# Pacing of the embedding-row gathers issued from GpSimd in the DLRM tower kernel

A Trainium2 kernel in raw Bass, reviewed for correctness before it was run.

## The reference

~~~python
import numpy as np
import jax
import jax.numpy as jnp
def _softmax(x, axis=-1):
    return jax.nn.softmax(x, axis=axis)
def _gelu(x):
    return jax.nn.gelu(x, approximate=True)
def _silu(x):
    return jax.nn.silu(x)
def _sigmoid(x):
    return jax.nn.sigmoid(x)
def _layernorm(x, axis=-1, eps=1e-05):
    m = jnp.mean(x, axis=axis, keepdims=True)
    v = jnp.var(x, axis=axis, keepdims=True)
    return (x - m) / jnp.sqrt(v + eps)
def _scatter_add(tgt, idx, src, axis=0):
    return tgt.at[idx].add(src)
def _segment_sum(src, seg, n):
    return jax.ops.segment_sum(src, seg, n)
kernel_name = 'mk_dlrm_tower_d1_rec_r8_937e51'
def setup_inputs(seed: int=0):
    np.random.seed(seed)
    _w = jnp.asarray
    def _rec_inputs():
        import jax
        import jax.numpy as jnp
        _tk = jax.random.key(seed)
        ids = jnp.stack([jax.random.randint(jax.random.fold_in(_tk, 200 + f), (512,), 0, v, jnp.int32) for f, v in enumerate([1250, 1000, 1250, 125000, 12500, 1250, 1000, 1000, 12500, 12500, 1000, 1250, 12500, 1000, 12500, 1000, 1000, 1250, 12500, 12500, 1250, 1000, 1000, 12500, 1000, 1000])], axis=1)
        tbl_0 = 0.05 * jax.random.normal(jax.random.fold_in(_tk, 500 + 0), (1250, 128), jnp.float32)
        tbl_1 = 0.05 * jax.random.normal(jax.random.fold_in(_tk, 500 + 1), (1000, 128), jnp.float32)
        tbl_2 = 0.05 * jax.random.normal(jax.random.fold_in(_tk, 500 + 2), (1250, 128), jnp.float32)
        tbl_3 = 0.05 * jax.random.normal(jax.random.fold_in(_tk, 500 + 3), (125000, 128), jnp.float32)
        tbl_4 = 0.05 * jax.random.normal(jax.random.fold_in(_tk, 500 + 4), (12500, 128), jnp.float32)
        tbl_5 = 0.05 * jax.random.normal(jax.random.fold_in(_tk, 500 + 5), (1250, 128), jnp.float32)
        tbl_6 = 0.05 * jax.random.normal(jax.random.fold_in(_tk, 500 + 6), (1000, 128), jnp.float32)
        tbl_7 = 0.05 * jax.random.normal(jax.random.fold_in(_tk, 500 + 7), (1000, 128), jnp.float32)
        tbl_8 = 0.05 * jax.random.normal(jax.random.fold_in(_tk, 500 + 8), (12500, 128), jnp.float32)
        tbl_9 = 0.05 * jax.random.normal(jax.random.fold_in(_tk, 500 + 9), (12500, 128), jnp.float32)
        tbl_10 = 0.05 * jax.random.normal(jax.random.fold_in(_tk, 500 + 10), (1000, 128), jnp.float32)
        tbl_11 = 0.05 * jax.random.normal(jax.random.fold_in(_tk, 500 + 11), (1250, 128), jnp.float32)
        tbl_12 = 0.05 * jax.random.normal(jax.random.fold_in(_tk, 500 + 12), (12500, 128), jnp.float32)
        tbl_13 = 0.05 * jax.random.normal(jax.random.fold_in(_tk, 500 + 13), (1000, 128), jnp.float32)
        tbl_14 = 0.05 * jax.random.normal(jax.random.fold_in(_tk, 500 + 14), (12500, 128), jnp.float32)
        tbl_15 = 0.05 * jax.random.normal(jax.random.fold_in(_tk, 500 + 15), (1000, 128), jnp.float32)
        tbl_16 = 0.05 * jax.random.normal(jax.random.fold_in(_tk, 500 + 16), (1000, 128), jnp.float32)
        tbl_17 = 0.05 * jax.random.normal(jax.random.fold_in(_tk, 500 + 17), (1250, 128), jnp.float32)
        tbl_18 = 0.05 * jax.random.normal(jax.random.fold_in(_tk, 500 + 18), (12500, 128), jnp.float32)
        tbl_19 = 0.05 * jax.random.normal(jax.random.fold_in(_tk, 500 + 19), (12500, 128), jnp.float32)
        tbl_20 = 0.05 * jax.random.normal(jax.random.fold_in(_tk, 500 + 20), (1250, 128), jnp.float32)
        tbl_21 = 0.05 * jax.random.normal(jax.random.fold_in(_tk, 500 + 21), (1000, 128), jnp.float32)
        tbl_22 = 0.05 * jax.random.normal(jax.random.fold_in(_tk, 500 + 22), (1000, 128), jnp.float32)
        tbl_23 = 0.05 * jax.random.normal(jax.random.fold_in(_tk, 500 + 23), (12500, 128), jnp.float32)
        tbl_24 = 0.05 * jax.random.normal(jax.random.fold_in(_tk, 500 + 24), (1000, 128), jnp.float32)
        tbl_25 = 0.05 * jax.random.normal(jax.random.fold_in(_tk, 500 + 25), (1000, 128), jnp.float32)
        _rk = jax.random.fold_in(_tk, 7)
        r_dense_features = -0.000520686 + 1.00062 * jax.random.normal(jax.random.fold_in(_rk, 101), (512, 128), jnp.float32)
        W_top1 = 0.0405887 * jax.random.normal(jax.random.fold_in(_tk, 801), (607, 512), jnp.float32)
        W_top2 = 0.0441942 * jax.random.normal(jax.random.fold_in(_tk, 802), (512, 256), jnp.float32)
        W_top3 = 0.0625 * jax.random.normal(jax.random.fold_in(_tk, 803), (256, 1), jnp.float32)
        b_top1 = jnp.zeros((512,), jnp.float32)
        b_top2 = jnp.zeros((256,), jnp.float32)
        return (r_dense_features, ids, tbl_0, tbl_1, tbl_2, tbl_3, tbl_4, tbl_5, tbl_6, tbl_7, tbl_8, tbl_9, tbl_10, tbl_11, tbl_12, tbl_13, tbl_14, tbl_15, tbl_16, tbl_17, tbl_18, tbl_19, tbl_20, tbl_21, tbl_22, tbl_23, tbl_24, tbl_25, W_top1, b_top1, W_top2, b_top2, W_top3)
    r_dense_features, ids, tbl_0, tbl_1, tbl_2, tbl_3, tbl_4, tbl_5, tbl_6, tbl_7, tbl_8, tbl_9, tbl_10, tbl_11, tbl_12, tbl_13, tbl_14, tbl_15, tbl_16, tbl_17, tbl_18, tbl_19, tbl_20, tbl_21, tbl_22, tbl_23, tbl_24, tbl_25, W_top1, b_top1, W_top2, b_top2, W_top3 = _rec_inputs()
    def _L0_rec_setup():
        import jax, jax.numpy as jnp
        import numpy as np
        NUM_SPARSE = 26
        EMBED_DIM = 128
        BATCH = 2048
        key = jax.random.key(seed)
        k1, k2 = jax.random.split(key)
        dense_features = jax.random.normal(k1, (BATCH, EMBED_DIM), dtype=jnp.float32)
        sparse_features = jax.random.normal(k2, (BATCH, NUM_SPARSE, EMBED_DIM), dtype=jnp.float32)
        return {'dense_features': dense_features, 'sparse_features': sparse_features}
    _L0_rec_all = _L0_rec_setup()
    _L0_rec_in = {k: v for k, v in _L0_rec_all.items() if k in ()}
    del _L0_rec_all
    return {'r_dense_features': r_dense_features, 'ids': ids, 'tbl_0': tbl_0, 'tbl_1': tbl_1, 'tbl_2': tbl_2, 'tbl_3': tbl_3, 'tbl_4': tbl_4, 'tbl_5': tbl_5, 'tbl_6': tbl_6, 'tbl_7': tbl_7, 'tbl_8': tbl_8, 'tbl_9': tbl_9, 'tbl_10': tbl_10, 'tbl_11': tbl_11, 'tbl_12': tbl_12, 'tbl_13': tbl_13, 'tbl_14': tbl_14, 'tbl_15': tbl_15, 'tbl_16': tbl_16, 'tbl_17': tbl_17, 'tbl_18': tbl_18, 'tbl_19': tbl_19, 'tbl_20': tbl_20, 'tbl_21': tbl_21, 'tbl_22': tbl_22, 'tbl_23': tbl_23, 'tbl_24': tbl_24, 'tbl_25': tbl_25, 'W_top1': W_top1, 'b_top1': b_top1, 'W_top2': W_top2, 'b_top2': b_top2, 'W_top3': W_top3}
def reference(r_dense_features, ids, tbl_0, tbl_1, tbl_2, tbl_3, tbl_4, tbl_5, tbl_6, tbl_7, tbl_8, tbl_9, tbl_10, tbl_11, tbl_12, tbl_13, tbl_14, tbl_15, tbl_16, tbl_17, tbl_18, tbl_19, tbl_20, tbl_21, tbl_22, tbl_23, tbl_24, tbl_25, W_top1, b_top1, W_top2, b_top2, W_top3):
    import jax
    import jax.numpy as jnp
    def _L0_rec_ref(dense_features, sparse_features):
        import jax, jax.numpy as jnp
        import numpy as np
        NUM_SPARSE = 26
        EMBED_DIM = 128
        BATCH = 2048
        F = NUM_SPARSE + 1
        combined = jnp.concatenate([dense_features[:, None, :], sparse_features], axis=1)
        interactions = jnp.einsum('bfd,bgd->bfg', combined, combined)
        iu, ju = jnp.triu_indices(F, k=1)
        interactions_flat = interactions[:, iu, ju]
        return jnp.concatenate([dense_features, interactions_flat], axis=1)
    e = jnp.stack([tbl_0[ids[:, 0]], tbl_1[ids[:, 1]], tbl_2[ids[:, 2]], tbl_3[ids[:, 3]], tbl_4[ids[:, 4]], tbl_5[ids[:, 5]], tbl_6[ids[:, 6]], tbl_7[ids[:, 7]], tbl_8[ids[:, 8]], tbl_9[ids[:, 9]], tbl_10[ids[:, 10]], tbl_11[ids[:, 11]], tbl_12[ids[:, 12]], tbl_13[ids[:, 13]], tbl_14[ids[:, 14]], tbl_15[ids[:, 15]], tbl_16[ids[:, 16]], tbl_17[ids[:, 17]], tbl_18[ids[:, 18]], tbl_19[ids[:, 19]], tbl_20[ids[:, 20]], tbl_21[ids[:, 21]], tbl_22[ids[:, 22]], tbl_23[ids[:, 23]], tbl_24[ids[:, 24]], tbl_25[ids[:, 25]]], axis=1)
    z = _L0_rec_ref(r_dense_features, e)
    z = z.reshape(z.shape[0], -1)
    h = jnp.concatenate([z, r_dense_features], axis=1)
    h = jnp.maximum(h @ W_top1 + b_top1, 0.0)
    h = jnp.maximum(h @ W_top2 + b_top2, 0.0)
    y = h @ W_top3
    return y
_drawn_inputs = setup_inputs
def setup_inputs(seed=0):
    import zlib
    import numpy as np
    out = dict(_drawn_inputs(seed))
    spreads = {'b_top1': (0.0, 0.1), 'b_top2': (0.0, 0.1)}
    factors = {}
    for name, (base, spread) in spreads.items():
        noise = np.random.default_rng([zlib.crc32(name.encode()), seed]).standard_normal(out[name].shape)
        drawn = base * np.exp(spread * noise) if base else spread * noise
        out[name] = jnp.asarray(drawn.astype(out[name].dtype))
    for name, factor in factors.items():
        out[name] = (out[name] * factor).astype(out[name].dtype)
    return out
~~~

## The kernel before

This version passed the check below.

~~~python
from contextlib import ExitStack
from itertools import combinations
import numpy as np
import concourse.bass as bass
from concourse import mybir
ALU = mybir.AluOpType
ACT = mybir.ActivationFunctionType
F32 = mybir.dt.float32
F32R = mybir.dt.float32r
I32 = mybir.dt.int32
U32 = mybir.dt.uint32
P = 128
BATCH, DIM, TABLES = 512, 128, 26
TILES = BATCH // P
FEATURES = TABLES + 1
H1, H2 = 512, 256
ROWS = [1250, 1000, 1250, 125000, 12500, 1250, 1000, 1000, 12500, 12500, 1000, 1250, 12500,
        1000, 12500, 1000, 1000, 1250, 12500, 12500, 1250, 1000, 1000, 12500, 1000, 1000]
ONEHOT = [1, 6, 7, 10, 13, 15, 16, 21, 22, 24, 25]
GATHERED = [t for t in range(TABLES) if t not in ONEHOT]
NOH, NG = len(ONEHOT), len(GATHERED)
CHUNKS = 8
PADDED_ROWS = P * CHUNKS
PARTS = 2
SLOT_FEATURE = [1 + t for t in ONEHOT] + [1 + t for t in GATHERED] + [0]
DENSE_SLOT = FEATURES - 1
AGAIN = [DENSE_SLOT] + [DENSE_SLOT - 4 + g for g in range(4)]
SLOTS = FEATURES + len(AGAIN)
VECTORS = 12
SINGLES = FEATURES - 2 * VECTORS
SINGLES_AT = 9
QUADS = P // 4
UNITS = [(0, 8), (8, 8), (16, 8), (24, 8)]
BLOCKS = 3
CLASSES = VECTORS // BLOCKS
SCALAR_MOVES = (2, 3)
GROUP = 4
GROUPS = [list(range(g, min(g + GROUP, NG - GROUP) if g < NG - GROUP else NG)) for g in (NG - GROUP, *range(0, NG - GROUP, GROUP))]
RING = 4
GROUP_BEHIND = {1: 1, 3: 1, 5: 1, 7: 1, 8: 1, 9: 1}
EARLY_GROUPS = sum(GROUP_BEHIND.values())
WARM_UP = 7
HALVES = 2
SPREAD_REGION = {"vector": 0, "scalar": 1}
EARLY_REGION = 1
SCALAR_SPREADS = 2
SCALAR_CHUNKS = 1
FILL = 10
SHORT_RUNS_FROM = 2
LATE_TILE = TILES - 1
def cast_pieces(i):
    return HALVES if i == 0 else 1
def cast_number(i, piece):
    return sum(cast_pieces(k) for k in range(i)) + piece
def vector_of(slot):
    return SINGLES_AT + slot if slot < SINGLES else (slot - SINGLES) // 2
def plan_pairs():
    rows_of = [[f] + [FEATURES + n for n, g in enumerate(AGAIN) if g == f] for f in range(FEATURES)]
    pair_at = {}
    def place(pair, seen):
        for a, b in (pair, pair[::-1]):
            for r in rows_of[a]:
                cell = (r, vector_of(b))
                if cell in seen:
                    continue
                seen.add(cell)
                if cell not in pair_at or place(pair_at[cell][0], seen):
                    pair_at[cell] = (pair, b)
                    return True
        return False
    for pair in combinations(range(FEATURES), 2):
        assert place(pair, set())
    return pair_at
PAIR_AT = plan_pairs()
def plan_steps():
    groups = [("group", t, g) for t in range(TILES) for g in range(len(GROUPS))]
    def take(n):
        out = groups[:n]
        del groups[:n]
        return out
    steps = [("bcast", 0), ("bcast", 1), ("fill",), ("cast", 0, 0), ("mark", 0, 0), ("low", 0, 0), ("cast", 0, 1), ("mark", 0, 1), ("low", 0, 1)]
    steps += [("cast", 1, 0), ("mark", 1, 0), ("low", 1, 0), ("mark", 1, 1)]
    for i in range(NOH):
        n = i + 2
        if n < NOH:
            steps.append(("cast", n, 0))
        steps.append(("onehot", i))
        if i % 2 or i == NOH - 1:
            steps.append(("pair", i // 2))
        if i == NOH - 1:
            steps.append(("pair_rest", i // 2))
        if n < NOH:
            steps += [("bcast", n), ("mark", n, 0), ("low", n, 0), ("mark", n, 1)]
        if i == 0:
            steps.append(("dense",))
        steps += take(GROUP_BEHIND.get(i, 0))
    def gram(t, u):
        return [("gram", t, u)]
    def grams(t):
        return [("gram", t, u) for u in range(len(UNITS))]
    def moves(t, parts=range(4)):
        return [("moves", t, j) for j in parts]
    def layer1(t):
        return [("layer1", t, 0), ("layer1", t, 1)]
    steps += gram(0, 0) + take(1) + gram(0, 1) + take(1) + gram(0, 2) + gram(0, 3) + [("sum",)]
    steps += gram(1, 0) + moves(0, [0, 1]) + gram(1, 1) + moves(0, [2]) + gram(1, 2) + moves(0, [3]) + gram(1, 3)
    steps += moves(1) + layer1(0) + take(4) + [("layer2", 0)] + grams(2)
    steps += take(2) + moves(2) + layer1(1) + take(1) + [("layer2", 1), ("layer1", 2, 0)] + take(1)
    steps += [("group_rest", *steps[-1][1:]), ("layer1", 2, 1)] + grams(3) + moves(3)
    return steps + [("layer2", 2)] + layer1(3) + [("layer2", 3), ("turn",)]
STEPS = plan_steps()
USES = [s for s in STEPS if s[0] in ("onehot", "group", "layer1", "layer2", "turn")]
USE = {s: n for n, s in enumerate(USES)}
LAST_PAIR = ("pair", (NOH - 1) // 2)
LAST_GROUP = ("group", LATE_TILE, len(GROUPS) - 1)
def evicted_by(s):
    if s[0] == "pair_rest":
        return ("vector",)
    if s[0] in ("dense", "pair", "group_rest", "turn"):
        return ("scalar",)
    if s[0] == "group":
        return ("vector",) if s[1] > 1 and s[2] in (0, 2) else ("scalar",)
    if s[0] == "layer1":
        return ("vector",) if s[2] == 1 else ("scalar",)
    return ("vector",) if s[0] == "layer2" else ()
EVICTIONS = {engine: [s for s in STEPS if engine in evicted_by(s)] for engine in ("scalar", "vector")}
def evictions_until(engine, s):
    return EVICTIONS[engine].index(s) + 1
def early_group(s):
    return s[0] == "group" and s[1] * len(GROUPS) + s[2] < EARLY_GROUPS
def plan_banks():
    bank_of, ring = {}, 0
    for s in USES:
        if early_group(s):
            bank_of[s] = ("early", (s[1] * len(GROUPS) + s[2]) % 2)
        else:
            bank_of[s] = ("ring", ring % RING)
            ring += 1
    emptied_by, holder = {}, {}
    for s in USES:
        if bank_of[s] in holder:
            before = holder[bank_of[s]]
            if before[0] == "onehot":
                before = ("pair", before[1] // 2)
            if before in (LAST_PAIR, LAST_GROUP):
                before = (f"{before[0]}_rest", *before[1:])
            emptied_by[s] = before
        holder[bank_of[s]] = s
    return bank_of, emptied_by
BANK_OF, FREED_WITH = plan_banks()
def build(nc, dense_t, dense_qj_t, masks, ids_cols, ids_rows, tables, w_pairs, w_dense_a, w_dense_b, b1, w2, b2, w3, out):
    ctx = ExitStack()
    with ctx:
        def sb(name, shape, dt=F32):
            return ctx.enter_context(nc.sbuf_tensor(name, shape, dt))
        def sem(name):
            return ctx.enter_context(nc.semaphore(name))
        idx = sb("idx", [P, TILES * TABLES], I32)
        ids_in = sb("ids_in", [NOH, BATCH], I32)
        ids_r = sb("ids_r", [NOH, BATCH], F32R)
        pick = sb("pick", [NOH, NOH], F32R)
        row = sb("row", [P, CHUNKS])
        minus_row = sb("minus_row", [P, CHUNKS])
        ident = sb("ident", [P, P])
        warm = sb("warm", [P, 2])
        gath = sb("gath", [P, LATE_TILE, NG, DIM])
        xT = sb("xT", [P, TILES, QUADS, 4, SLOTS])
        table = sb("table", [P, 3, CHUNKS * DIM])
        parts = sb("parts", [P, 2, PARTS, CHUNKS * DIM], F32R)
        distance = sb("distance", [P, 2, BATCH])
        ids_bc = sb("ids_bc", [P, 2, BATCH], I32)
        onehot = sb("onehot", [P, 2, CHUNKS, BATCH], F32R)
        overlaid = sb("overlaid", [P, VECTORS + SINGLES], I32)
        stage = sb("stage", [P, 2, 2, VECTORS, QUADS])
        pairs = sb("pairs", [P, 2, BLOCKS, P])
        wp = sb("wp", [P, BLOCKS, H1])
        wd = sb("wd", [P, 3, H1])
        denseT = sb("denseT", [P, BATCH])
        dense_qj = sb("dense_qj", [P, BATCH])
        b1_sb = sb("b1_sb", [P, H1 // P])
        w2_sb = sb("w2_sb", [P, H1 // P, H2])
        b2_bc = sb("b2_bc", [P, H2])
        w3_bc = sb("w3_bc", [P, H2])
        h1T = sb("h1T", [P, 2, H1 // P, P])
        h2 = sb("h2", [P, H2])
        h2w = sb("h2w", [P, H2])
        y = sb("y", [P, TILES])
        y_rows = sb("y_rows", [TILES, P])
        bank = [ctx.enter_context(nc.psum_tensor(f"bank{i}", [P, 2, 512], F32)) for i in range(RING // 2)]
        gram = [ctx.enter_context(nc.psum_tensor(f"gram{i}", [P, 2, 512], F32)) for i in range(len(UNITS) // 2)]
        idx_loaded = sem("idx_loaded")
        ids_loaded = sem("ids_loaded")
        ids_rounded = sem("ids_rounded")
        pick_ready = sem("pick_ready")
        bcast_full = sem("bcast_full")
        ids_bc_loaded = [sem(f"ids_bc_loaded{i}") for i in range(NOH)]
        table_loaded = [sem(f"table_loaded{i}") for i in range(NOH)]
        denseT_loaded = sem("denseT_loaded")
        dense_qj_loaded = sem("dense_qj_loaded")
        warm_zeroed = sem("warm_zeroed")
        wd_loaded = sem("wd_loaded")
        wp_loaded = sem("wp_loaded")
        b1_loaded = sem("b1_loaded")
        w2_loaded = sem("w2_loaded")
        b2_loaded = sem("b2_loaded")
        w3_loaded = sem("w3_loaded")
        rows_in = [[sem(f"rows_in{p}_{g}") for g in range(len(GROUPS))] for p in range(TILES)]
        last_row_in = [[sem(f"last_row_in{p}_{g}") for g in range(len(GROUPS))] for p in range(TILES)]
        ident_zeroed = sem("ident_zeroed")
        ident_ready = sem("ident_ready")
        row_ready = sem("row_ready")
        minus_row_ready = sem("minus_row_ready")
        odd_overlaid = sem("odd_overlaid")
        wd_summed = sem("wd_summed")
        distance_ready = sem("distance_ready")
        onehots_ready = {"scalar": sem("onehots_by_scalar"), "vector": sem("onehots_by_vector")}
        high_ready = sem("high_ready")
        parts_ready = sem("parts_ready")
        bank_full = sem("bank_full")
        freed = {"scalar": sem("freed_by_scalar"), "vector": sem("freed_by_vector")}
        gram_full = sem("gram_full")
        base_copied = sem("base_copied")
        masks_loaded = sem("masks_loaded")
        staged = sem("staged")
        moved = {"scalar": sem("moved_by_scalar"), "vector": sem("moved_by_vector")}
        h2_biased = sem("h2_biased")
        y_ready = sem("y_ready")
        y_turned = sem("y_turned")
        y_stored = sem("y_stored")
        block = ctx.enter_context(nc.Block())
        def gathered(t, s):
            if t < LATE_TILE:
                return gath[:, t, s, :]
            return table[:, s // CHUNKS, s % CHUNKS * DIM:(s % CHUNKS + 1) * DIM]
        def bank_at(s):
            where, n = BANK_OF[s]
            if where == "ring":
                return bank[n // 2][:, n % 2, :]
            return gram[EARLY_REGION][:, n, :]
        @block.sync
        def _(sp):
            sp.dma_start(idx[:], ids_cols).then_inc(idx_loaded, 16)
            def load_table(i):
                if i >= 3:
                    sp.wait_ge(parts_ready, cast_number(i - 2, 0))
                sp.dma_start(table[:, i % 3, :], tables[ONEHOT[i]].rearrange("(p c) d -> p (c d)", c=CHUNKS)
                             ).then_inc(table_loaded[i], 16)
            def spread_ids(i):
                if i >= SCALAR_SPREADS + 2:
                    sp.wait_ge(onehots_ready["scalar"], HALVES * SCALAR_CHUNKS * (i - 1))
                sp.dma_start(ids_bc[:, i % 2, :], ids_rows[i:i + 1, :].broadcast_to([P, BATCH])
                             ).then_inc(ids_bc_loaded[i], 16)
            load_table(0)
            load_table(1)
            spread_ids(2)
            load_table(2)
            sp.dma_start(dense_qj[:], dense_qj_t).then_inc(dense_qj_loaded, 16)
            for i in range(3, NOH):
                load_table(i)
                spread_ids(i)
            sp.dma_start(denseT[:], dense_t).then_inc(denseT_loaded, 16)
            sp.dma_start(wd[:, 0, :], w_dense_a).then_inc(wd_loaded, 16)
            sp.dma_start(wd[:, 1, :], w_dense_b).then_inc(wd_loaded, 16)
            sp.dma_start(overlaid[:], masks).then_inc(masks_loaded, 16)
            sp.dma_start(wp[:], w_pairs).then_inc(wp_loaded, 16)
            sp.dma_start(b1_sb[:], b1).then_inc(b1_loaded, 16)
            sp.dma_start(w2_sb[:], w2).then_inc(w2_loaded, 16)
            sp.dma_start(b2_bc[:], b2.broadcast_to([P, H2])).then_inc(b2_loaded, 16)
            sp.dma_start(w3_bc[:], w3.broadcast_to([P, H2])).then_inc(w3_loaded, 16)
            sp.wait_ge(y_turned, 1)
            sp.dma_start(out.rearrange("(t p) o -> t (p o)", t=TILES), y_rows[:]).then_inc(y_stored, 16)
            sp.wait_ge(y_stored, 16)
        @block.gpsimd
        def _(pool):
            nc.gpsimd.memset(ident[:], 0.0).then_inc(ident_zeroed, 1)
            pool.wait_ge(ident_zeroed, 1)
            nc.gpsimd.affine_select(out=ident[:], in_=ident[:], compare_op=ALU.not_equal, fill=1.0, base=0,
                                    pattern=[[-1, P]], channel_multiplier=1).then_inc(ident_ready, 1)
            nc.gpsimd.iota(row[:], [[1, CHUNKS]], base=0, channel_multiplier=CHUNKS,
                           allow_small_or_imprecise_dtypes=True).then_inc(row_ready, 1)
            nc.gpsimd.iota(minus_row[:], [[-1, CHUNKS]], base=0, channel_multiplier=-CHUNKS,
                           allow_small_or_imprecise_dtypes=True).then_inc(minus_row_ready, 1)
            pool.wait_ge(idx_loaded, 16)
            for t in range(TILES):
                if t == LATE_TILE:
                    pool.wait_ge(parts_ready, cast_number(NOH, 0))
                for g, group in enumerate(GROUPS):
                    for s in group:
                        landed = last_row_in if s == group[-1] else rows_in
                        nc.gpsimd.indirect_dma_start(
                            gathered(t, s), None, tables[GATHERED[s]],
                            bass.IndirectOffsetOnAxis(
                                idx[:, t * TABLES + GATHERED[s]:t * TABLES + GATHERED[s] + 1].bitcast(U32), 0),
                        ).then_inc(landed[t][g], 16)
                    if t >= SHORT_RUNS_FROM or g % 2:
                        pool.wait_ge(rows_in[t][g], 16 * (len(group) - 1))
        def unit_columns(s, slots, vectors):
            _, t, u = s
            first_quad, quads = UNITS[u]
            return (stage[:, t % 2, :, vectors, first_quad:first_quad + quads],
                    gram[u // 2][:, u % 2, 0:quads * 2 * FEATURES].rearrange("p (q j c) -> p j c q", j=2, c=FEATURES
                                                                             )[:, :, slots, :])
        def overlay_mask(columns, quads):
            n = columns.stop - columns.start
            return overlaid[:, columns].unsqueeze(1).unsqueeze(3).broadcast_to([P, 2, n, quads])
        def bcast_bank(i, engine):
            return gram[SPREAD_REGION[engine]][:, i % 2, :]
        def scalar_ids(i):
            return bcast_bank(i, "scalar") if i < SCALAR_SPREADS else ids_bc[:, i % 2, :]
        def half_chunks(half):
            n = CHUNKS // HALVES
            chunks = list(range(half * n, half * n + n))
            return chunks[:n - SCALAR_CHUNKS], chunks[n - SCALAR_CHUNKS:]
        def cast_columns(i, piece):
            n = CHUNKS * DIM // cast_pieces(i)
            return slice(piece * n, piece * n + n)
        def moves(s, classes):
            _, t, j = s
            for k in classes:
                yield (pairs[32 * k:32 * k + 32, t % 2, :, QUADS * j:QUADS * j + QUADS],
                       stage[32 * j:32 * j + 32, t % 2, j % 2, BLOCKS * k:BLOCKS * k + BLOCKS, :])
        def pair_slots(s, first_tile, tiles):
            first = 2 * s[1]
            both = min(2, NOH - first)
            n = slice(first_tile * P, (first_tile + tiles) * P)
            return (xT[:, first_tile:first_tile + tiles, :, :, first:first + both].rearrange("p t q j s -> p (t q j) s"),
                    bank[s[1] % (RING // 2)][:, 0:both, n].rearrange("p s n -> p n s"))
        def group_slots(s, first_quad, quads):
            _, t, g = s
            n = len(GROUPS[g])
            firsts = [NOH + GROUPS[g][0]]
            if firsts[0] in AGAIN:
                firsts.append(FEATURES + AGAIN.index(firsts[0]))
            for s0 in firsts:
                yield (xT[:, t, first_quad:first_quad + quads, :, s0:s0 + n].rearrange("p q j s -> p (q j) s"),
                       bank_at(s)[:, 0:n * P].rearrange("p (s n) -> p n s", s=n)[:, 4 * first_quad:4 * (first_quad + quads), :])
        def hidden(s):
            _, t, half = s
            for n in range(H1 // P // HALVES):
                c = half * (H1 // P // HALVES) + n
                yield h1T[:, t % 2, c, :], bank_at(s)[:, n * P:(n + 1) * P], b1_sb[:, c:c + 1]
        @block.scalar
        def _(act):
            act.dma_start(ids_in[:], ids_rows).then_inc(ids_loaded, 16)
            act.wait_ge(warm_zeroed, 1)
            nc.scalar.activation(warm[:, 1:2], warm[:, 0:1], ACT.Abs)
            act.wait_ge(minus_row_ready, 1)
            for s in STEPS:
                if s in USE and "scalar" in evicted_by(s):
                    act.wait_ge(bank_full, USE[s] + 1)
                if s[0] == "cast":
                    _, i, piece = s
                    act.wait_ge(table_loaded[i], 16)
                    if i >= 2:
                        act.wait_ge(bank_full, USE[("onehot", i - 2)] + 1)
                    c = cast_columns(i, piece)
                    nc.scalar.copy(parts[:, i % 2, 0, c], table[:, i % 3, c]).then_inc(high_ready, 1)
                elif s[0] == "mark":
                    _, i, half = s
                    if half == 0:
                        if i < SCALAR_SPREADS:
                            act.wait_ge(bcast_full, i + 1)
                        else:
                            act.wait_ge(ids_bc_loaded[i], 16)
                    for k, c in enumerate(half_chunks(half)[1]):
                        n = (HALVES * i + half) * SCALAR_CHUNKS + k
                        if n >= 2:
                            act.wait_ge(onehots_ready["scalar"], n - 1)
                        nc.scalar.activation(distance[:, n % 2, :], scalar_ids(i), ACT.Abs,
                                             bias=minus_row[:, c:c + 1]).then_inc(distance_ready, 1)
                        act.wait_ge(distance_ready, n + 1)
                        nc.scalar.activation(onehot[:, i % 2, c, :], distance[:, n % 2, :], ACT.Relu, bias=1.0,
                                             scale=-1.0).then_inc(onehots_ready["scalar"], 1)
                elif s[0] == "gram":
                    n = len(UNITS) * s[1] + s[2]
                    act.wait_ge(gram_full, n + 1)
                    t, u = s[1:]
                    if t >= 2 and u == 0:
                        act.wait_ge(moved["vector"], t - 1)
                    dst, src = unit_columns(s, slice(SINGLES, FEATURES, 2), slice(0, VECTORS))
                    nc.scalar.copy(dst, src).then_inc(base_copied, 1)
                elif s[0] == "moves":
                    _, t, j = s
                    if j == 0:
                        if t >= 2:
                            act.wait_ge(bank_full, USE[("layer1", t - 2, 1)] + 1)
                        act.wait_ge(staged, len(UNITS) * (t + 1))
                    for dst, src in moves(s, SCALAR_MOVES):
                        last = nc.scalar.copy(dst, src)
                    if j == 3:
                        last.then_inc(moved["scalar"], 1)
                elif s[0] == "layer1" and "scalar" in evicted_by(s):
                    if s == ("layer1", 0, 0):
                        act.wait_ge(b1_loaded, 16)
                    if s[1] >= 2:
                        act.wait_ge(bank_full, USE[("layer2", s[1] - 2)] + 1)
                    for dst, src, bias in hidden(s):
                        last = nc.scalar.activation(dst, src, ACT.Relu, bias=bias)
                    last.then_inc(freed["scalar"], 1)
                elif s[0] == "turn":
                    nc.scalar.copy(y_rows[:], bank_at(s)[0:TILES, 0:P]).then_inc(y_turned, 1)
                elif s[0] == "dense":
                    act.wait_ge(dense_qj_loaded, 16)
                    nc.scalar.copy(xT[:, :, :, :, DENSE_SLOT:DENSE_SLOT + 2].rearrange("p t q j s -> p (t q j) s"),
                                   dense_qj[:].unsqueeze(2).broadcast_to([P, BATCH, 2])).then_inc(freed["scalar"], 1)
                elif s[0] == "pair":
                    act.wait_ge(bank_full, USE[("onehot", min(2 * s[1] + 1, NOH - 1))] + 1)
                    dst, src = pair_slots(s, 0, TILES // 2 if s == LAST_PAIR else TILES)
                    nc.scalar.copy(dst, src).then_inc(freed["scalar"], 1)
                elif s[0] == "group" and "scalar" in evicted_by(s):
                    for dst, src in group_slots(s, 0, QUADS // 2 if s == LAST_GROUP else QUADS):
                        last = nc.scalar.copy(dst, src)
                    last.then_inc(freed["scalar"], 1)
                elif s[0] == "group_rest":
                    for dst, src in group_slots(LAST_GROUP, QUADS // 2, QUADS // 2):
                        last = nc.scalar.copy(dst, src)
                    last.then_inc(freed["scalar"], 1)
        @block.vector
        def _(dve):
            nc.vector.memset(warm[:], 0.0).then_inc(warm_zeroed, 1)
            dve.wait_ge(ident_ready, 1)
            nc.vector.tensor_copy(pick[:], ident[0:NOH, 0:NOH]).then_inc(pick_ready, 1)
            dve.wait_ge(ids_loaded, 16)
            nc.vector.tensor_copy(ids_r[:], ids_in[:]).then_inc(ids_rounded, 1)
            dve.wait_ge(row_ready, 1)
            for s in STEPS:
                if s in USE and "vector" in evicted_by(s):
                    dve.wait_ge(bank_full, USE[s] + 1)
                if s[0] == "low":
                    _, i, piece = s
                    dve.wait_ge(high_ready, cast_number(i, piece) + 1)
                    c = cast_columns(i, piece)
                    nc.vector.tensor_tensor(parts[:, i % 2, 1, c], table[:, i % 3, c],
                                            parts[:, i % 2, 0, c].bitcast(F32), ALU.subtract).then_inc(parts_ready, 1)
                elif s[0] == "mark":
                    _, i, half = s
                    if half == 0:
                        dve.wait_ge(bcast_full, i + 1)
                    chunks = half_chunks(half)[0]
                    c = slice(chunks[0], chunks[-1] + 1)
                    nc.vector.tensor_tensor(
                        onehot[:, i % 2, c, :],
                        bcast_bank(i, "vector").unsqueeze(1).broadcast_to([P, len(chunks), BATCH]),
                        row[:, c].unsqueeze(2).broadcast_to([P, len(chunks), BATCH]), ALU.is_equal
                    ).then_inc(onehots_ready["vector"], 1)
                elif s[0] == "gram":
                    n = len(UNITS) * s[1] + s[2]
                    if n == 0:
                        dve.wait_ge(masks_loaded, 16)
                    t, u = s[1:]
                    dve.wait_ge(base_copied, n + 1)
                    quads = UNITS[u][1]
                    dst, src = unit_columns(s, slice(SINGLES + 1, FEATURES, 2), slice(0, VECTORS))
                    nc.vector.copy_predicated(dst, overlay_mask(slice(0, VECTORS), quads), src).then_inc(odd_overlaid, 1)
                    dve.wait_ge(odd_overlaid, n + 1)
                    dst, src = unit_columns(s, slice(0, SINGLES), slice(SINGLES_AT, SINGLES_AT + SINGLES))
                    nc.vector.copy_predicated(dst, overlay_mask(slice(VECTORS, VECTORS + SINGLES), quads), src
                                              ).then_inc(staged, 1)
                elif s[0] == "moves":
                    _, t, j = s
                    if j == 0:
                        if t >= 2:
                            dve.wait_ge(bank_full, USE[("layer1", t - 2, 1)] + 1)
                        dve.wait_ge(staged, len(UNITS) * (t + 1))
                    for dst, src in moves(s, [k for k in range(CLASSES) if k not in SCALAR_MOVES]):
                        last = nc.vector.tensor_copy(dst, src)
                    if j == 3:
                        last.then_inc(moved["vector"], 1)
                elif s[0] == "layer1" and "vector" in evicted_by(s):
                    if s == ("layer1", 0, 1):
                        dve.wait_ge(b1_loaded, 16)
                    if s[1] >= 2:
                        dve.wait_ge(bank_full, USE[("layer2", s[1] - 2)] + 1)
                    for dst, src, bias in hidden(s):
                        last = nc.vector.tensor_scalar(dst, src, bias, 0.0, ALU.add, ALU.max)
                    last.then_inc(freed["vector"], 1)
                elif s[0] == "layer2":
                    t = s[1]
                    if t == 0:
                        dve.wait_ge(b2_loaded, 16)
                        dve.wait_ge(w3_loaded, 16)
                    else:
                        dve.wait_ge(y_ready, t)
                    nc.vector.tensor_tensor(h2[:], bank_at(s)[:, 0:H2], b2_bc[:], ALU.add
                                            ).then_inc(freed["vector"], 1)
                    dve.wait_ge(freed["vector"], evictions_until("vector", s))
                    nc.vector.scalar_tensor_tensor(out=h2w[:], in0=h2[:], scalar=0.0, in1=w3_bc[:], op0=ALU.max,
                                                   op1=ALU.mult, accum_out=y[:, t:t + 1]).then_inc(y_ready, 1)
                elif s[0] == "pair_rest":
                    dve.wait_ge(freed["scalar"], evictions_until("scalar", LAST_PAIR))
                    dst, src = pair_slots(LAST_PAIR, TILES // 2, TILES // 2)
                    nc.vector.tensor_copy(dst, src).then_inc(freed["vector"], 1)
                elif s[0] == "group" and "vector" in evicted_by(s):
                    for dst, src in group_slots(s, 0, QUADS):
                        last = nc.vector.tensor_copy(dst, src)
                    last.then_inc(freed["vector"], 1)
                elif s[0] == "sum":
                    dve.wait_ge(wd_loaded, 32)
                    nc.vector.tensor_tensor(wd[:, 2, :], wd[:, 0, :], wd[:, 1, :], ALU.add).then_inc(wd_summed, 1)
        @block.tensor
        def _(pe):
            def wait_evicted(engine, s):
                pe.wait_ge(freed[engine], evictions_until(engine, s))
            def wait_slots(t, u):
                groups = [("group", t, g) for g in range(len(GROUPS))]
                for engine, evictions in EVICTIONS.items():
                    last = [s for s in evictions if s[0] in ("dense", "pair") or s in groups or
                            (s[0] == "pair_rest" and t >= TILES // 2) or
                            (s[0] == "group_rest" and t == LATE_TILE and UNITS[u][0] >= QUADS // 2)]
                    if last:
                        wait_evicted(engine, last[-1])
            pe.wait_ge(ident_ready, 1)
            for _ in range(WARM_UP):
                nc.tensor.transpose(bank[0][:, 0, 0:P], ident[:], ident[:])
            for s in STEPS:
                if s in USE:
                    dst = bank_at(s)
                    if s in FREED_WITH:
                        for engine in evicted_by(FREED_WITH[s]):
                            wait_evicted(engine, FREED_WITH[s])
                if s[0] == "bcast":
                    i = s[1]
                    if i == 0:
                        pe.wait_ge(pick_ready, 1)
                        pe.wait_ge(ids_rounded, 1)
                    for engine in ("vector", "scalar") if i < SCALAR_SPREADS else ("vector",):
                        last = nc.tensor.matmul(bcast_bank(i, engine), pick[:, i:i + 1].broadcast_to([NOH, P]),
                                                ids_r[:], start=True, stop=True)
                    last.then_inc(bcast_full, 1)
                if s[0] == "fill":
                    for _ in range(FILL):
                        nc.tensor.transpose(bank[0][:, 0, 0:P], ident[:], ident[:])
                if s[0] == "onehot":
                    i = s[1]
                    for c in range(CHUNKS):
                        if c % (CHUNKS // HALVES) == 0:
                            half = HALVES * i + c // (CHUNKS // HALVES)
                            pe.wait_ge(onehots_ready["scalar"], SCALAR_CHUNKS * (half + 1))
                            pe.wait_ge(onehots_ready["vector"], half + 1)
                            piece = c // (CHUNKS // HALVES)
                            if piece < cast_pieces(i):
                                pe.wait_ge(parts_ready, cast_number(i, piece) + 1)
                        for part in range(PARTS):
                            last = nc.tensor.matmul(dst, parts[:, i % 2, part, c * DIM:(c + 1) * DIM],
                                                    onehot[:, i % 2, c, :],
                                                    start=(c == 0 and part == 0),
                                                    stop=(c == CHUNKS - 1 and part == PARTS - 1))
                    last.then_inc(bank_full, 1)
                elif s[0] == "group":
                    _, t, g = s
                    pe.wait_ge(rows_in[t][g], 16 * (len(GROUPS[g]) - 1))
                    pe.wait_ge(last_row_in[t][g], 16)
                    for n, slot in enumerate(GROUPS[g]):
                        last = nc.tensor.transpose(dst[:, n * P:(n + 1) * P], gathered(t, slot), ident[:])
                    last.then_inc(bank_full, 1)
                elif s[0] == "gram":
                    _, t, u = s
                    n = len(UNITS) * t + u
                    wait_slots(t, u)
                    first_quad, quads = UNITS[u]
                    if n == 0:
                        wait_evicted("scalar", [s for s in EVICTIONS["scalar"] if early_group(s)][-1])
                    if t >= 1:
                        pe.wait_ge(staged, n - len(UNITS) + 1)
                    for q in range(quads):
                        for half in range(2):
                            items = xT[:, t, first_quad + q, 2 * half:2 * half + 2, :]
                            last = nc.tensor.matmul(
                                gram[u // 2][64 * half:64 * half + 64, u % 2,
                                             q * 2 * FEATURES:(q + 1) * 2 * FEATURES],
                                items, items[:, :, 0:FEATURES], start=True, stop=True)
                    last.then_inc(gram_full, 1)
                elif s[0] == "layer1":
                    _, t, half = s
                    if t == 0:
                        pe.wait_ge(wd_summed, 1)
                        pe.wait_ge(denseT_loaded, 16)
                        pe.wait_ge(wp_loaded, 16)
                    for engine in moved:
                        pe.wait_ge(moved[engine], t + 1)
                    for n in range(H1 // P // HALVES):
                        h = slice((half * (H1 // P // HALVES) + n) * P, (half * (H1 // P // HALVES) + n + 1) * P)
                        to = dst[:, n * P:(n + 1) * P]
                        nc.tensor.matmul(to, wd[:, 2, h], denseT[:, t * P:(t + 1) * P], start=True, stop=False)
                        for r in range(BLOCKS):
                            last = nc.tensor.matmul(to, wp[:, r, h], pairs[:, t % 2, r, :],
                                                    start=False, stop=(r == BLOCKS - 1))
                    last.then_inc(bank_full, 1)
                elif s[0] == "layer2":
                    t = s[1]
                    if t == 0:
                        pe.wait_ge(w2_loaded, 16)
                    for c in range(H1 // P):
                        if c % (H1 // P // HALVES) == 0:
                            half = ("layer1", t, c // (H1 // P // HALVES))
                            wait_evicted(evicted_by(half)[0], half)
                        last = nc.tensor.matmul(dst[:, 0:H2], h1T[:, t % 2, c, :], w2_sb[:, c, :],
                                                start=(c == 0), stop=(c == H1 // P - 1))
                    last.then_inc(bank_full, 1)
                elif s[0] == "turn":
                    pe.wait_ge(y_ready, TILES)
                    nc.tensor.matmul(dst[0:TILES, 0:P], y[:], ident[:], start=True, stop=True).then_inc(bank_full, 1)
def pair_rows():
    first = np.cumsum([0] + [FEATURES - 1 - f for f in range(FEATURES - 1)])
    rows = np.full((P, BLOCKS), -1)
    for (r, m), (pair, _) in PAIR_AT.items():
        lo, hi = sorted(SLOT_FEATURE[slot] for slot in pair)
        rows[32 * (m // BLOCKS) + r, m % BLOCKS] = DIM + first[lo] + hi - lo - 1
    assert sorted(rows[rows >= 0]) == list(range(DIM, DIM + FEATURES * (FEATURES - 1) // 2))
    return rows
def overlay_masks():
    slots = list(range(SINGLES + 1, FEATURES, 2)) + list(range(SINGLES))
    masks = np.zeros((SLOTS, len(slots)), np.int32)
    for (r, m), (_, column) in PAIR_AT.items():
        if column in slots:
            masks[r, slots.index(column)] = 1
    return np.tile(masks, (4, 1))
def kernel(**inputs):
    import concourse.bacc as bacc
    from concourse.bass_utils import run_bass_kernel_spmd
    w1 = np.asarray(inputs["W_top1"])
    ids = np.asarray(inputs["ids"])
    rows = pair_rows()
    w_pairs = np.zeros((P, BLOCKS, H1), w1.dtype)
    w_pairs[rows >= 0] = w1[rows[rows >= 0]]
    arrays = {
        "dense_t": np.asarray(inputs["r_dense_features"]).T,
        "dense_qj": np.asarray(inputs["r_dense_features"]).reshape(TILES, 4, QUADS, DIM).transpose(3, 0, 2, 1
                                                                                              ).reshape(DIM, BATCH),
        "masks": overlay_masks(),
        "ids_cols": ids.reshape(TILES, 4, QUADS, TABLES).transpose(2, 1, 0, 3).reshape(P, TILES * TABLES),
        "ids_rows": ids.T[ONEHOT].reshape(NOH, TILES, 4, QUADS).transpose(0, 1, 3, 2).reshape(NOH, BATCH),
        **{f"tbl_{t}": np.asarray(inputs[f"tbl_{t}"]) for t in GATHERED},
        **{f"tbl_{t}": np.pad(np.asarray(inputs[f"tbl_{t}"]), ((0, PADDED_ROWS - ROWS[t]), (0, 0))) for t in ONEHOT},
        "w_pairs": w_pairs,
        "w_dense_a": w1[:DIM],
        "w_dense_b": w1[-DIM:],
        "b1": np.asarray(inputs["b_top1"]).reshape(H1 // P, P).T,
        "w2": np.asarray(inputs["W_top2"]).reshape(H1 // P, P, H2).transpose(1, 0, 2),
        "b2": np.asarray(inputs["b_top2"]).reshape(1, H2),
        "w3": np.asarray(inputs["W_top3"]).reshape(1, H2),
    }
    arrays = {f"in_{k}": np.ascontiguousarray(v) for k, v in arrays.items()}
    nc = bacc.Bacc("TRN2", target_bir_lowering=False, num_devices=1)
    aps = {k[3:]: nc.dram_tensor(k, v.shape, mybir.dt.from_np(v.dtype), kind="ExternalInput").ap()
           for k, v in arrays.items()}
    out = nc.dram_tensor("out", (BATCH, 1), F32, kind="ExternalOutput").ap()
    build(nc, aps["dense_t"], aps["dense_qj"], aps["masks"], aps["ids_cols"], aps["ids_rows"], [aps[f"tbl_{t}"] for t in range(TABLES)],
          aps["w_pairs"], aps["w_dense_a"], aps["w_dense_b"], aps["b1"], aps["w2"], aps["b2"], aps["w3"], out)
    return run_bass_kernel_spmd(nc, [arrays], core_ids=[0]).results[0]["out"]
~~~

## The change

The kernel gathers 15 of the 26 embedding tables with indirect DMAs from the GpSimd queue, in groups of three or four rows per batch tile. The change paces the first two batch tiles differently. GpSimd now pauses after every group instead of every second one, and goes on as soon as all but two of the group's gathers have landed. The queue should stay steadily fed with shorter bursts, while the later tiles keep their existing pacing.

~~~diff
--- before.py
+++ after.py
@@ -291,10 +291,12 @@
                             gathered(t, s), None, tables[GATHERED[s]],
                             bass.IndirectOffsetOnAxis(
                                 idx[:, t * TABLES + GATHERED[s]:t * TABLES + GATHERED[s] + 1].bitcast(U32), 0),
                         ).then_inc(landed[t][g], 16)
-                    if t >= SHORT_RUNS_FROM or g % 2:
+                    if t >= SHORT_RUNS_FROM:
                         pool.wait_ge(rows_in[t][g], 16 * (len(group) - 1))
+                    else:
+                        pool.wait_ge(rows_in[t][g], 16 * (len(group) - 2))
         def unit_columns(s, slots, vectors):
             _, t, u = s
             first_quad, quads = UNITS[u]
             return (stage[:, t % 2, :, vectors, first_quad:first_quad + quads],
~~~

## The check

The check is the build for the chip, then a run in the instruction-level simulator with its race detector on. The run must end, and the outputs must be finite and agree with the reference within bounds. The ways it can end:

A. it passes
B. a data race: two accesses to the same memory (SBUF, PSUM or DRAM) that nothing orders, a PSUM bank conflict among them
C. a semaphore race: a wait that different increments can meet, or an increment or clear that is not ordered with a wait and can change what the wait sees
D. deadlock or hang: instructions wait on each other for ever, whether the build finds the cycle, the simulator stops, or the run times out
E. NaN or inf turns up in an output or on the way
F. wrong values: finite, but they differ from the reference by more than the check allows
G. a read of memory that was never written or still holds another tile's data, or an access out of bounds
H. the build refuses the kernel: no space, an operand or instruction that the hardware rules do not allow, or a check of the builder such as low-precision accumulation
I. the chip stops the program with an error

## The review, before the run

Only GpSimd's waits change, so the questions are what they count, what they ordered, and whether anything relied on them.

**Counts.** `NG` is 15 and `GROUPS` is built from starts 11, 0, 4, 8, giving lengths 4, 4, 4, 3. `landed = last_row_in if s == group[-1] else rows_in` sends the last gather of each group to its own semaphore. `rows_in[t][g]` therefore receives 48, 48, 48, 32 in total. The new wait for t = 0 and 1 asks for `16 * (len(group) - 2)`, which is 32, 32, 32, 16. Every threshold is reachable and is below the total, so nothing can hang here.

**Meaning of the partial wait (least trusted).** Take t = 0, g = 0, with gathers 11, 12, 13, 14 issued back to back. Gathers 11, 12 and 13 each add 16 to `rows_in[0][0]`, and no wait stands between them. The wait for 32 can be met by 11 and 12, by 11 and 13, by 12 and 13, or by a mix of partial engine completions from all three. In the three-row group, the wait for 16 can be met by either of two gathers.

The Trainium skill's page "DMA: Bandwidth & Descriptors" says that one DMA's sixteen increments come from engines that finish independently, and that a wait shared by two DMAs in flight can pass on the later one's early completions. A common issuing queue does not remove this, because that page says the same queue does not order completions. There are eight such waits, four groups on each of two tiles.

**How the old code avoided it.** The old wait asked for `16 * (len(group) - 1)`, the whole total of `rows_in[t][g]`. Only one set of increments can meet it. The separate `last_row_in` semaphore lets GpSimd wait for all but one gather without a partial count. Other shared DMA counts follow the same rule: `wd_loaded` takes two loads and is waited on at 32, while table and id loads have one semaphore each. The new branch is the only wait below the total on a semaphore with several DMAs in flight.

**Does data depend on it?** No. For t below `LATE_TILE`, `gath[:, t, s, :]` is a distinct region per gather and is never reused. PE waits for the full `rows_in[t][g]` count and for `last_row_in[t][g]` at 16 before any transpose. So no stale row is read, and values would be right. A detector that checks the wait itself would still object, because which increments satisfy it is undetermined.

**Checked and found safe.**
- Tile 3 gathers overwrite `table`. They still follow `pool.wait_ge(parts_ready, cast_number(NOH, 0))`, which covers every low-part read, and each low part follows its high-part copy.
- `idx` is loaded before the first gather and never written again.
- Tiles 2 and 3 keep the full-count wait.
- Queue depth: the old code could leave about eight gathers outstanding. If they drain in order, the new one has at most two left plus four issued, so descriptor space is not under more pressure.
- PSUM banks, the ring plan, `freed`, `bank_full`, `staged` and `moved` are untouched.
- Each semaphore belongs to one (t, g) pair and is never cleared or reused, so no increments carry over.
- Numerics, shapes and dtypes are identical to the passing version.

The remaining way to pass is a detector that treats gathers on one GpSimd queue as completing in order. The effort spent on separate `last_row_in` semaphores argues against that.

A 0.14, B 0.03, C 0.79, D 0.01, E 0.00, F 0.01, G 0.01, H 0.01, I 0.00

Forecast: C

## The result

The version failed with a semaphore race.

~~~text
SemaphoreRace: Pool (I-125) waits for semaphore $136 rows_in0_0 >= 32, which can be met by Pool (I-113) (incremented it to 16), Pool (I-116) (incremented it to 32) and also by Pool (I-116) (incremented it to 32), Pool (I-119) (incremented it to 48): on hardware the wait may pass after either.
~~~

## The repair

A later version passed the same check. Against the failing version:

~~~diff
--- before.py
+++ after.py
@@ -48,6 +48,8 @@
 FILL = 10
 SHORT_RUNS_FROM = 2
 LATE_TILE = TILES - 1
+def paced_by(t, group):
+    return len(group) - (1 if t >= SHORT_RUNS_FROM else 2)
 def cast_pieces(i):
     return HALVES if i == 0 else 1
 def cast_number(i, piece):
@@ -205,7 +207,7 @@
         b2_loaded = sem("b2_loaded")
         w3_loaded = sem("w3_loaded")
         rows_in = [[sem(f"rows_in{p}_{g}") for g in range(len(GROUPS))] for p in range(TILES)]
-        last_row_in = [[sem(f"last_row_in{p}_{g}") for g in range(len(GROUPS))] for p in range(TILES)]
+        last_rows_in = [[sem(f"last_rows_in{p}_{g}") for g in range(len(GROUPS))] for p in range(TILES)]
         ident_zeroed = sem("ident_zeroed")
         ident_ready = sem("ident_ready")
         row_ready = sem("row_ready")
@@ -286,16 +288,13 @@
                     pool.wait_ge(parts_ready, cast_number(NOH, 0))
                 for g, group in enumerate(GROUPS):
                     for s in group:
-                        landed = last_row_in if s == group[-1] else rows_in
+                        landed = rows_in if s in group[:paced_by(t, group)] else last_rows_in
                         nc.gpsimd.indirect_dma_start(
                             gathered(t, s), None, tables[GATHERED[s]],
                             bass.IndirectOffsetOnAxis(
                                 idx[:, t * TABLES + GATHERED[s]:t * TABLES + GATHERED[s] + 1].bitcast(U32), 0),
                         ).then_inc(landed[t][g], 16)
-                    if t >= SHORT_RUNS_FROM:
-                        pool.wait_ge(rows_in[t][g], 16 * (len(group) - 1))
-                    else:
-                        pool.wait_ge(rows_in[t][g], 16 * (len(group) - 2))
+                    pool.wait_ge(rows_in[t][g], 16 * paced_by(t, group))
         def unit_columns(s, slots, vectors):
             _, t, u = s
             first_quad, quads = UNITS[u]
@@ -550,8 +549,8 @@
                     last.then_inc(bank_full, 1)
                 elif s[0] == "group":
                     _, t, g = s
-                    pe.wait_ge(rows_in[t][g], 16 * (len(GROUPS[g]) - 1))
-                    pe.wait_ge(last_row_in[t][g], 16)
+                    pe.wait_ge(rows_in[t][g], 16 * paced_by(t, GROUPS[g]))
+                    pe.wait_ge(last_rows_in[t][g], 16 * (len(GROUPS[g]) - paced_by(t, GROUPS[g])))
                     for n, slot in enumerate(GROUPS[g]):
                         last = nc.tensor.transpose(dst[:, n * P:(n + 1) * P], gathered(t, slot), ident[:])
                     last.then_inc(bank_full, 1)
~~~

## Which parts matter

Each of these was run through the same check:

- only the part of the repair at lines 51 to 51 (from `def cast_pieces(i):`) of the failing version: failed with a semaphore race, as before
- the repair without its part at lines 295 to 298 (from `if t >= SHORT_RUNS_FROM:`) of the failing version: passed the check

## Why

**The fault.** In the failing version the first gathers of a group share one semaphore, and for the first two tiles GpSimd waits for only part of that semaphore's total. Two lines combine:

`landed = last_row_in if s == group[-1] else rows_in`

`pool.wait_ge(rows_in[t][g], 16 * (len(group) - 2))`

**The arithmetic.** `GROUPS[0]` starts at slot `NG - GROUP` = 11 and holds four slots. For t = 0, g = 0 the first three gathers add 16 each to `rows_in[0][0]`, and the fourth adds 16 to `last_row_in[0][0]`. The total on `rows_in[0][0]` is 48, and no wait stands between the three gathers. The new wait asks for 16 * (4 - 2) = 32.

The tool lists exactly these three increments: I-113 to 16, I-116 to 32 and I-119 to 48. It reports that I-113 with I-116 can meet the wait, and that I-116 with I-119 can meet it too. The passing wait therefore does not say which gathers have landed.

The older version waited for `16 * (len(group) - 1)`, the whole total, which only one set of increments can reach. The same flaw stands in all eight groups of tiles 0 and 1. The message shows the first of them. For the three-row group the wait is for 16 of 32.

**What removes it.** The repair moves the split between the two semaphores to the place where the wait needs it:

`landed = rows_in if s in group[:paced_by(t, group)] else last_rows_in`

For tiles 0 and 1, `paced_by` gives 2 for a four-row group and 1 for a three-row group. `rows_in` now totals 32 or 16, which is exactly what the unchanged threshold asks for. The other two gathers of each group count on `last_rows_in`. This is a cure for the wait, since passing it now means that particular named gathers have landed. Tiles 2 and 3 keep the split of all but one and one.

The PE waits must follow the split. For tiles 0 and 1 they become 32 and 32 for four rows, and 16 and 32 for three rows. With only the `landed` line changed, PE would still ask `rows_in` for `16 * (len(GROUPS[g]) - 1)`, which is 48 against a total of 32, so it would never go on (not run). It would also look for only 16 on the other semaphore.

**What the runs decide.**
- Adding only the helper `paced_by` failed as before. An unused function changes nothing, though the repaired `landed` line calls it.
- The repair without the replaced `if`/`else` passed. That replacement is tidying, because both branches already give `16 * paced_by(t, group)`. The threshold the tool complained about never had to change.

The rename from `last_row_in` to `last_rows_in` has no effect of its own. By the code, the working parts are the `landed` line and the two PE waits. Neither was run alone.

**Not settled.** No run shows whether the failing version's output would have matched the reference, since it stopped at the race. No timing is shown for either pacing.

## On a chip

By the code, wrong values are not to be expected on a chip: each `gath` region of tiles 0 and 1 is written by one gather, and PE waits for all increments of both semaphores before it reads. The pacing itself would be undetermined, because the Trainium skill's page "DMA: Bandwidth & Descriptors" says that early engine completions of a later DMA can fill a shared count. No chip run is shown.

## The review in hindsight

The review was right in cause and letter. The deciding step was to count `rows_in[0][0]` to a total of 48, set the new threshold of 32 against it, and list the sets of gathers that reach 32. The tool's message names two of those sets. The review then kept this apart from the data question. It showed that PE waits for the full counts, and so chose the semaphore race over wrong values or a data race. Comparing with the older wait, which asked for the whole total, explained why that version passed.

One small argument is weaker than it looks. The queue-depth line says "If they drain in order, the new one has at most two left plus four issued" and concludes that descriptor space is not under more pressure. The same review had just said that the queue does not order completions, and that partial increments from all three gathers can meet the wait. Under that reading more than two gathers of a group may still be unfinished. The forecast did not rest on this line.

## What to carry to other kernels

When a change lowers a wait's threshold, add up every increment that semaphore can have received by that point, landed or still in flight. If the threshold is below the sum and several of the increments come from separate DMAs still in flight, several sets may be able to meet it, and the check can reject that even where no data depends on the wait. To wait for some of a batch, give exactly those DMAs their own semaphore and wait for its full total. Then recompute every other wait on both semaphores.
